# A change to a kernel

A Trainium2 kernel in raw Bass. Each change is traced through the code before it is run; then its result is given, and at the end why.

## The inputs

From the reference program:

~~~python
kernel_name = 'mk_macaron_d1_jaxref_r4_a1d12e'
_drawn_inputs = setup_inputs
def setup_inputs(seed: int=0):
    np.random.seed(seed)
    _w = jnp.asarray
    def _L0_attn_setup():
        import jax, jax.numpy as jnp
        import numpy as np
        D_MODEL = 512
        key = jax.random.key(seed)
        kx, kw, kb = jax.random.split(key, 3)
        B, T, D = (4, 1024, D_MODEL)
        x = jax.random.normal(kx, (B, T, D), dtype=jnp.float32)
        scale = 1.0 / np.sqrt(D)
        W = jax.random.uniform(kw, (D, 3 * D), dtype=jnp.float32, minval=-scale, maxval=scale)
        b = jax.random.uniform(kb, (3 * D,), dtype=jnp.float32, minval=-scale, maxval=scale)
        return {'x': x, 'W': W, 'b': b}
    _L0_attn_in = _L0_attn_setup()
    def _L0_ffn_setup():
        import jax, jax.numpy as jnp
        import numpy as np
        EPS = 1e-06
        Q_B = 128.0
        def layer_norm(x):
            mean = jnp.mean(x, axis=-1, keepdims=True)
            var = jnp.var(x, axis=-1, keepdims=True)
            return (x - mean) / jnp.sqrt(var + EPS)
        def absmax_quant(x):
            gamma = jnp.max(jnp.abs(x), axis=-1, keepdims=True)
            x_hat = jnp.clip(x * Q_B / gamma, -Q_B + EPS, Q_B - EPS)
            return x_hat * gamma / Q_B
        def ternarize_weights(w):
            gamma = jnp.mean(jnp.abs(w))
            return jnp.sign(jnp.round(w / (gamma + EPS))) * gamma
        def bitlinear(x, w):
            xn = layer_norm(x)
            x_hat = xn + jax.lax.stop_gradient(absmax_quant(xn) - xn)
            w_hat = w + jax.lax.stop_gradient(ternarize_weights(w) - w)
            return jnp.einsum('bsd,od->bso', x_hat, w_hat)
        key = jax.random.key(seed)
        k1, k2, k3 = jax.random.split(key, 3)
        B, S, D = (4, 512, 512)
        x = jax.random.normal(k1, (B, S, D), dtype=jnp.float32)
        w_fc = jax.random.normal(k2, (4 * D, D), dtype=jnp.float32) / np.sqrt(D)
        w_proj = jax.random.normal(k3, (D, 4 * D), dtype=jnp.float32) / np.sqrt(4 * D)
        return {'x': x, 'w_fc': w_fc, 'w_proj': w_proj}
    _L0_ffn_in = _L0_ffn_setup()
    _d = {'L0_attn_x': _L0_attn_in['x'], 'L0_attn_W': _L0_attn_in['W'], 'L0_attn_b': _L0_attn_in['b'], 'L0_ffn_w_fc': _L0_ffn_in['w_fc'], 'L0_ffn_w_proj': _L0_ffn_in['w_proj']}
    _x0 = _d['L0_attn_x']
    _d['L0_attn_x'] = jax.random.normal(jax.random.fold_in(jax.random.key(seed), 1), (2, 2048, 512), dtype=_x0.dtype)
    del _x0
    return _d
def setup_inputs(seed=0):
    import zlib
    import numpy as np
    out = dict(_drawn_inputs(seed))
    spreads = {}
    factors = {'L0_attn_b': 8.0}
    for name, (base, spread) in spreads.items():
        noise = np.random.default_rng([zlib.crc32(name.encode()), seed]).standard_normal(out[name].shape)
        drawn = base * np.exp(spread * noise) if base else spread * noise
        out[name] = jnp.asarray(drawn.astype(out[name].dtype))
    for name, factor in factors.items():
        out[name] = (out[name] * factor).astype(out[name].dtype)
    return out
~~~

## The kernel

This version passes the check below. Parts that the changes do not touch are left out, as marked.

~~~python
from contextlib import ExitStack
import concourse.bass as bass
from concourse import mybir
F32 = mybir.dt.float32
F16 = mybir.dt.float16
ALU = mybir.AluOpType
ACT = mybir.ActivationFunctionType
AX = mybir.AxisListType
P = 128
EPS_LN = 1e-5
EPS_BIT = 1e-6
XS = 2048.0
# ... lines 13 to 15 left out
def wait(eng, sem, value):
    if isinstance(value, int) and value <= 0:
        return
    eng.wait_ge(sem, value)
def macaron_kernel(nc, x, WT, W, b, wfT, wpT, out):
    NB, T, D = x.shape
    F = wfT.shape[1]
    DC = D // P
    FB = F // P
    SUB = 4
    TOK = SUB * P
    NT = NB * T // TOK
    TPB = T // TOK
    RING = 4
    LAG = 4
    STEPS = FB
# ... lines 32 to 39 left out
    with ExitStack() as ctx:
# ... lines 41 to 44 left out
        X = sb("X", [P, NS, D])
        wf = sb("wf", [P, DC, F], F16)
        wp = sb("wp", [P, FB, D], F16)
# ... lines 48 to 51 left out
        sq = sb("sq", [P, RING, TOK])
        Gacc = sb("Gacc", [P, DC, D])
        acc1 = sb("acc1", [P, TOK])
# ... lines 55 to 69 left out
        gf = region(6144, 2048).rearrange("p (r t) -> p r t", r=4)
# ... lines 71 to 82 left out
        wp_st = [X[:, 2 * SUB:4 * SUB, :], region(2048, 4096).rearrange("p (c d) -> p c d", d=D)]
# ... lines 84 to 91 left out
        ve, pw, rz, zz, rf = (small(n, SUB) for n in ("ve", "pw", "rz", "zz", "rf"))
        veA, pwA = small("veA", SUB), small("pwA", SUB)
# ... lines 94 to 97 left out
        absum = small("absum", 2, 5)
# ... lines 99 to 112 left out
        A = [bank(f"A{s}") for s in range(SUB)]
# ... lines 114 to 117 left out
        s_wp = [sem(f"wp_loaded{c}") for c in range(4)]
# ... lines 119 to 122 left out
        abs_dve, abs_act = sem("abs_dve"), sem("abs_act")
# ... lines 124 to 131 left out
        ln_stat, ln_aggr, ln_pre, ln_pow, ln_r, ln_v, ln_hi, ln_lo = (
            {k: sem(f"{n}{k}") for k in "FAQ"} for n in
            ("ln_stat", "ln_aggr", "ln_pre", "ln_pow", "ln_r", "ln_v", "ln_hi", "ln_lo"))
        ln_mean = {k: sem(f"ln_mean{k}") for k in "FA"}
        t_ready, t_saved = sem("t_ready"), sem("t_saved")
        h_ready, gelu_done, sq_done, hi_done, lo_done, acc_done, acc_one, proj_done = (
            sem(n) for n in ("h_ready", "gelu_done", "sq_done", "hi_done", "lo_done", "acc_done",
                             "acc_one", "proj_done"))
# ... lines 140 to 157 left out
        def _(sp):
# ... lines 159 to 164 left out
            for c in range(4):
                sp.dma_start(wp_st[c // 2][:, 4 * (c % 2):4 * (c % 2) + 4, :],
                             wp_v[:, 4 * c:4 * c + 4, :]).then_inc(s_wp[c], 16)
# ... lines 168 to 186 left out
                    if c >= 2:
                        sp.wait_ge(gu_saved, 2 * (DC * o + c - 1))
                        sp.wait_ge(mw_prod, 3 * (DC * o + c - 1))
                    sp.dma_start(Wst[c % 2], W_v[:, DC - 1 - c, :].rearrange("p (j d) -> p j d", j=3)
                                 ).then_inc(s_wst[c % 2], 16)
            with sp.Fori(0, NT - 1) as m:
                sp.wait_ge(x_sub, SUB * (m + NT + 1))
                sp.dma_start(out_v[:, bass.ts(m, SUB), :], X[:, bass.ts(m, SUB), :]).then_inc(out_stored, 16)
            for s in range(SUB):
                r = (NT - 1) * SUB + s
                sp.wait_ge(x_sub, SUB * (2 * NT - 1) + s + 1)
                sp.dma_start(out_v[:, r, :], X[:, r, :]).then_inc(out_stored, 16)
            sp.wait_ge(out_stored, 16 * (NT - 1 + SUB))
        @block.gpsimd
        def _(pool):
            nc.gpsimd.memset(half[:], -0.5).then_inc(const_ready, 1)
            nc.gpsimd.memset(ones32[:], 1.0).then_inc(const_ready, 1)
            nc.gpsimd.memset(ones16[:], 1.0).then_inc(const_ready, 1)
            nc.gpsimd.memset(id32[:], 0.0).then_inc(const_ready, 1)
            nc.gpsimd.memset(id16[:], 0.0).then_inc(const_ready, 1)
            pool.wait_ge(const_ready, 5)
            for m in (id32, id16):
                nc.gpsimd.affine_select(out=m[:], in_=m[:], compare_op=ALU.not_equal, fill=1.0, base=0,
                                        pattern=[[-1, P]], channel_multiplier=1).then_inc(const_ready, 1)
# ... lines 211 to 221 stand in the diff
                    for i in range(3):
                        pool.wait_ge(mw_prod, 3 * (DC * o + g) + i + 1)
                        if g > 1:
                            pool.wait_ge(mw_ready, 3 * ((DC - 1) * o + g - 2) + i + 1)
                        nc.gpsimd.tensor_tensor(mu_sum[i], mu_sum[i], mu_term[i], ALU.add).then_inc(mw_ready, 1)
            rsqrt(pw, ve, ln_pre["F"], ln_pow["F"], 0)
            tile(0, False, True)
            with pool.Fori(1, TPB + 1) as n:
                tile(n, True, True)
            quad(0)
            rsqrt(ip, prod, red_chain, s_pow, 0, RC)
# ... lines 233 to 245 stand in the diff
            def transposes(i, k, src, sm_lo, dst_bank, done, chunk=0):
                ps = dst_bank[:].bitcast(F16).rearrange("p (h c t) -> p h c t", h=2, c=DC)
                pe.wait_ge(sm_lo, SUB * k + i + 1)
                for h in range(2):
                    for c in range(DC):
                        last = nc.tensor.transpose(ps[:, h, c, :], src[:, h, i, c * P:(c + 1) * P], id16[:])
                last.then_inc(done, 1)
            def fc(n, b):
                B = FB * n + b
                wait(pe, gelu_done, B - 1)
                for c in range(DC):
                    for h in range(2):
                        last = nc.tensor.matmul(H[b % 2][:], wf[:, c, b * P:(b + 1) * P], xT[:, h, c, :],
                                                start=(c == 0 and h == 0), stop=(c == DC - 1 and h == 1))
                last.then_inc(h_ready, 1)
            def proj(n, b):
                pe.wait_ge(lo_done, FB * n + b + 1)
                if b == 0:
                    wait(pe, x_sub, SUB * n)
                for s in range(SUB):
                    for h in range(2):
                        last = nc.tensor.matmul(A[s][:], G2[:, b % LAG, h, s * P:(s + 1) * P], wp[:, b, :],
                                                start=(b == 0 and h == 0), stop=(b == FB - 1 and h == 1))
                    if b == FB - 1:
                        last.then_inc(p_sub, 1)
                if b < FB - 1:
                    last.then_inc(proj_done, 1)
            def gram(n, m):
                if m == 0:
                    pe.wait_ge(ln_lo["A"], SUB * n)
# ... lines 276 to 308 left out
            def tile(n, with_gram, with_q, nxt, hooks=None):
                n_has_q[0] = with_q
                if with_q:
# ... lines 312 to 315 left out
                for b in range(LAG):
# ... lines 317 to 321 left out
                    if with_q and b in (1, 2):
                        q_product(n, b - 1)
                for b in range(LAG, STEPS):
# ... lines 325 to 330 left out
                    if with_q:
                        if b in (5, 6):
                            q_transpose(n, b - 3)
                        if b in (7, 8):
                            q_product(n, b - 5)
                    if with_gram and 10 <= b < 14:
                        if hooks and b == 10:
                            pe.wait_ge(u_saved, 8)
                        gram(n, b - 10)
                for i in range(SUB):
                    if hooks and i == 0:
                        pe.wait_ge(tern_p, 4)
                    if i == 3:
                        stats(n, nxt)
                    proj(n, FB - LAG + i)
                    if nxt and i < 2:
                        if i == 0:
                            if with_gram:
                                pe.wait_ge(gram_saved, DC * n)
                            if with_q:
                                pe.wait_ge(q_mul, SUB * (n - (NT - 2)))
                            if hooks:
                                pe.wait_ge(tsum_saved, 1)
                        else:
                            pe.wait_ge(gelu_done, FB * (n + 1))
                        for j in (2 * i, 2 * i + 1):
# ... lines 357 to 362 stand in the diff
                    for s in range(SUB):
                        last = nc.tensor.matmul(S[0][:, SUB * j + s:SUB * j + s + 1], a[:, s * P:(s + 1) * P],
                                                ones32[:, 0:1], start=True, stop=True)
                last.then_inc(stat_ready, 1)
            def quad(o, n):
                pe.wait_ge(g_lo, DC * (o + 1))
                pe.wait_ge(t_saved, SUB * (n + 2))
                pe.wait_ge(post_step, POST * n + 4)
                for h in range(2):
                    ps = S[h][:].bitcast(F16)
                    k = 0
                    for i in range(DC - 1):
                        for j in range(i + 1, DC):
                            last = nc.tensor.transpose(ps[:, k * P:(k + 1) * P], GH[:, h, i, j * P:(j + 1) * P],
                                                       id16[:])
                            k += 1
                    last.then_inc(gt_ready, 1)
                for g in range(DC):
                    m = DC - 1 - g
                    if g == 1:
                        pe.wait_ge(gt_saved, 2 * (o + 1))
                    for j, r in ((1, 0), (0, 1)):
                        r += 2 if g % 2 == 0 else 0
                        if g >= 2:
# ... lines 387 to 401 left out
                    a = sums[:, r, :] if r < 4 else more[:, r - 4, :]
                    for c in range(DC):
                        last = nc.tensor.matmul(H[0][:, DC * r + c:DC * r + c + 1], a[:, c * P:(c + 1) * P],
                                                ones32[:, 0:1], start=True, stop=True)
                last.then_inc(red_ready, 1)
                pe.wait_ge(red_saved, o + 1)
            def rows(o, n):
                pe.wait_ge(t_saved, SUB * (n + 2))
                pe.wait_ge(post_step, POST * n + 4)
                for j in range(2):
                    pe.wait_ge(s_diag, 2 * o + j + 1)
                    for c in range(DC):
                        last = nc.tensor.matmul(S[j][:, c * P:(c + 1) * P], ones32[:], diag[:, j, c, :],
                                                start=True, stop=True)
                    last.then_inc(s_row, 1)
                pe.wait_ge(s_saved, 2 * (o + 1))
            pe.wait_ge(const_ready, 7)
            for i in range(SUB):
                transposes(i, 0, hl, ln_lo["F"], QB[i], t_ready)
            pe.wait_ge(abs_dve, 3)
            pe.wait_ge(abs_act, 2)
            nc.tensor.matmul(A[1][:, 0:5], ones32[:], absum[:, 0, :], start=True, stop=True
                             ).then_inc(total_ready, 1)
            def first(b):
# ... lines 426 to 432 stand in the diff
                    pe.wait_ge(scal, 7)
                if b == 14:
                    pe.wait_ge(tern_p, 4)
                    for c in range(FB):
                        last = nc.tensor.matmul(S[1][:], ones16[:], wp[:, c, :], start=(c == 0),
# ... lines 438 to 445 stand in the diff
                        else:
                            pe.wait_ge(t_saved, 2 * SUB)
                            pe.wait_ge(post_step, 4)
                        ps = S[i % 2][:].bitcast(F16).rearrange("p (h c t) -> p h c t", h=2, c=DC)
                        for h in range(2):
                            for c in range(DC):
                                last = nc.tensor.transpose(ps[:, h, c, :], ut[:, i % 2, h, c * P:(c + 1) * P],
                                                           id16[:])
                        last.then_inc(u_ready, 1)
            tile(0, False, False, True, first)
            tile(1, True, False, True, second)
            with pe.Fori(2, TPB + 1) as n:
                tile(n, True, False, True)
            quad(0, TPB)
            with pe.Fori(TPB + 1, NT - 1) as n:
                tile(n, True, False, True)
            rows(0, NT - 2)
            with pe.Fori(NT - 1, NT + 1) as n:
                tile(n, True, True, True)
            quad(1, NT)
            with pe.Fori(NT + 1, NT + 3) as n:
                tile(n, False, True, True)
            rows(1, NT + 2)
            with pe.Fori(NT + 3, 2 * NT - 1) as n:
# ... lines 470 to 472 left out
        def _(act):
            def ln_wait(kind, k, half, before=None):
                if half:
                    act.wait_ge(ln_lo[kind], SUB * k + 2)
                else:
                    if kind == "F":
                        act.wait_ge(ln_r["F"], 4 * (k + 1))
                    elif kind == "A":
                        act.wait_ge(ln_r["A"], 2 * (k + 1))
                    if before:
                        act.wait_ge(*before)
            def ln_rows(kind, k, t, dst, half):
                buf = ub if kind == "Q" else vb
                for s in (2 * half, 2 * half + 1):
                    if kind == "F":
                        nb, r = nbF[:, s:s + 1], rf[:, s:s + 1]
                    else:
                        nb, r = nbA[:, bass.ds(SUB * t + s, 1)], rA[:, bass.ds(SUB * t + s, 1)]
                    nc.scalar.activation(buf[:, s % 2, :], X[:, SUB * t + s, :], ACT.Identity, bias=nb, scale=r
                                         ).then_inc(ln_v[kind], 1)
                for s in (2 * half, 2 * half + 1):
                    act.wait_ge(ln_v[kind], SUB * k + s + 1)
                    nc.scalar.activation(dst[:, 0, s, :], buf[:, s % 2, :], ACT.Copy).then_inc(ln_hi[kind], 1)
            def save_transposed(i, k, dst, ready, done):
                act.wait_ge(ready, SUB * k + i + 1)
                nc.scalar.activation(dst, QB[i][:].bitcast(F16).rearrange("p (h c t) -> p h c t", h=2, c=DC),
                                     ACT.Copy).then_inc(done, 1)
            def save_q(m, s):
                act.wait_ge(qt_ready, SUB * m + s + 1)
                if s >= 2:
                    act.wait_ge(q_ready, SUB * m + s - 1)
                nc.scalar.activation(qT[:, s % 2], S[s % 2][:].bitcast(F16).rearrange(
                    "p (h c t) -> p h c t", h=2, c=DC), ACT.Copy).then_inc(qt_saved, 1)
            def gelu(n, b):
# ... lines 507 to 512 stand in the diff
                B = FB * n + b
                act.wait_ge(gelu_done, B + 1)
                if b >= LAG:
                    act.wait_ge(proj_done, (FB - 1) * n + b - LAG + 1)
                else:
                    wait(act, p_sub, SUB * n)
                nc.scalar.activation(G2[:, b % LAG, 0, :], gf[:, b % RING, :], ACT.Copy, scale=kap[:, 0:1]
                                     ).then_inc(hi_done, 1)
                wait(act, acc_done, B - RING + 1)
                if rows:
                    kind, k, t, dst, half, before = rows
                    ln_wait(kind, k, half, before)
                nc.scalar.activation(sq[:, b % RING, :], gf[:, b % RING, :], ACT.Square).then_inc(sq_done, 1)
            def tile(n, with_gram, with_q, nxt, hooks=None, next_q=True):
                m = n - (NT - 1)
                t = n + 1 - NT if with_q else n + 1
                for b in range(STEPS + 1):
                    if with_q and b == 0:
                        save_q(m, 0)
                        save_q(m, 1)
                    if b < STEPS:
                        gelu(n, b)
                    rows = []
                    if with_q and next_q and b in (10, 12):
                        rows = ["Q", m + 1, m + 1, hlQ, (b - 10) // 2, (q_saved, SUB * (m + 1))]
                    if with_gram and b in (4, 6):
                        rows = ["A", n - 1, n - 1, hlA, (b - 4) // 2, (ln_lo["F"], SUB * (n + 1))]
                    if nxt and b in (11, 13):
                        rows = ["F", n + 1, t, hl, (b - 11) // 2,
                                (ln_lo["A"], SUB * n) if with_gram else (ln_lo["F"], SUB * (n + 1))]
                    if b:
                        split(n, b - 1, rows)
                    if rows:
                        ln_rows(*rows[:-1])
                    if hooks:
                        hooks(b)
                    if with_q:
                        if b in (6, 7):
                            save_q(m, b - 4)
                if nxt:
                    for i in range(SUB):
                        if i == 0:
                            act.wait_ge(h_ready, FB * (n + 1))
                        save_transposed(i, n + 1, xT[:, :, :, i * P:(i + 1) * P], t_ready, t_saved)
            act.wait_ge(const_ready, 1)
            nc.scalar.activation(warm[:], half[:, 0:1], ACT.Gelu)
            dump = qT[:].rearrange("p a h c t -> p (a h c t)")
            sums_done = [0]
            def abs_sum(src, dst, view=dump):
                wait(act, abs_act, sums_done[0])
                nc.scalar.activation(view, src, ACT.Abs, accum_out=dst).then_inc(abs_act, 1)
                sums_done[0] += 1
            def abs_sum_p(c):
                act.wait_ge(s_wp[c], 16)
                abs_sum(wp_st[c // 2][:, 4 * (c % 2):4 * (c % 2) + 4, :], absum[:, 1, c:c + 1],
                        dump.rearrange("p (c d) -> p c d", d=D))
            act.wait_ge(s_x[0], 16)
            ln_wait("F", 0, 0)
            ln_rows("F", 0, 0, hl, 0)
            act.wait_ge(s_wf[1], 16)
            abs_sum(wf_st[:, 1, :], absum[:, 0, 1:2])
            ln_wait("F", 0, 1)
            ln_rows("F", 0, 0, hl, 1)
            act.wait_ge(s_wf[3], 16)
            abs_sum(wf_st[:, 3, F // 2:F], absum[:, 0, 4:5], dump[:, 0:F // 2])
            for i in range(SUB):
                save_transposed(i, 0, xT[:, :, :, i * P:(i + 1) * P], t_ready, t_saved)
            abs_sum_p(0)
# ... lines 581 to 602 stand in the diff
                    act.wait_ge(s_x[2], 16)
            tile(0, False, False, True, first)
            tile(1, True, False, True, second)
            for t in range(3, NT):
                act.wait_ge(s_x[t], 16)
            with act.Fori(2, TPB + 1) as n:
                tile(n, True, False, True)
            def quad(o):
                act.wait_ge(gt_ready, 2 * o + 1)
                k = 0
                for i in range(DC - 1):
                    w = DC - 1 - i
                    last = nc.scalar.activation(
                        GH[:, 0, i + 1:DC, i * P:(i + 1) * P],
                        S[0][:].bitcast(F16)[:, k * P:(k + w) * P].rearrange("p (c d) -> p c d", c=w), ACT.Copy)
                    k += w
                last.then_inc(gt_saved, 1)
                for g in range(DC):
                    m = DC - 1 - g
                    if g == 0:
                        act.wait_ge(mu_saved, TPB * (o + 1))
                        act.wait_ge(ln_lo["F"], SUB * (TPB * (o + 1) + 2))
                    act.wait_ge(s_wst[g % 2], 16 * (2 * o + g // 2 + 1))
                    for i, j in enumerate((1, 2, 0)):
# ... lines 627 to 646 left out
        def _(dve):
# ... lines 648 to 650 left out
            def ln_var(kind, k, t):
# ... lines 652 to 654 left out
                V.tensor_tensor(msum[:], stats[:, :, 1], stats[:, :, 4], ALU.add).then_inc(ln_aggr[kind], 1)
                V.tensor_tensor(mdif[:], stats[:, :, 1], stats[:, :, 4], ALU.subtract).then_inc(ln_aggr[kind], 1)
                V.tensor_tensor(vsum[:], stats[:, :, 2], stats[:, :, 5], ALU.add).then_inc(ln_aggr[kind], 1)
# ... lines 658 to 663 left out
                V.tensor_tensor(vtot[:], vsum[:], vdif[:], ALU.add).then_inc(ln_aggr[kind], 1)
                dve.wait_ge(ln_aggr[kind], A0 + 5)
                if kind == "A":
                    V.tensor_scalar(veA[:], vtot[:], 1.0 / D, EPS_LN, ALU.mult, ALU.add).then_inc(ln_pre["A"], 1)
                else:
                    V.tensor_scalar(ve[:], vtot[:], (1.0 + EPS_BIT) / D, EPS_LN * EPS_BIT, ALU.mult, ALU.add
                                    ).then_inc(ln_pre["F"], 1)
                    V.reciprocal(rz[:], vtot[:]).then_inc(ln_r["F"], 1)
            def ln_scale(kind, k, t):
                if kind == "A":
                    dve.wait_ge(ln_pow["A"], k + 1)
                    V.tensor_scalar(rA[:, bass.ts(t, SUB)], pwA[:], XS, None, ALU.mult).then_inc(ln_r["A"], 1)
                    dve.wait_ge(ln_r["A"], 2 * k + 1)
                    dve.wait_ge(ln_mean["A"], k + 1)
                    V.scalar_tensor_tensor(nbA[:, bass.ts(t, SUB)], mA[:], -1.0, rA[:, bass.ts(t, SUB)],
                                           ALU.mult, ALU.mult).then_inc(ln_r["A"], 1)
                else:
                    dve.wait_ge(ln_r["F"], 4 * k + 1)
                    V.tensor_tensor(zz[:], rz[:], vtot[:], ALU.mult).then_inc(ln_r["F"], 1)
                    dve.wait_ge(ln_r["F"], 4 * k + 2)
                    dve.wait_ge(ln_pow["F"], k + 1)
                    V.scalar_tensor_tensor(rf[:], pw[:], XS, zz[:], ALU.mult, ALU.mult).then_inc(ln_r["F"], 1)
                    dve.wait_ge(ln_r["F"], 4 * k + 3)
                    dve.wait_ge(ln_mean["F"], k + 1)
                    V.scalar_tensor_tensor(nbF[:], mF[:], -1.0, rf[:], ALU.mult, ALU.mult).then_inc(ln_r["F"], 1)
            def ln_low(kind, k, s, dst):
                buf = ub if kind == "Q" else vb
                dve.wait_ge(ln_hi[kind], SUB * k + s + 1)
                dve.wait_ge(ln_v[kind], SUB * k + s + 1)
                V.tensor_tensor(dst[:, 1, s, :], buf[:, s % 2, :], dst[:, 0, s, :], ALU.subtract
                                ).then_inc(ln_lo[kind], 1)
            def ln_lows(kind, k, half, dst):
                ln_low(kind, k, 2 * half, dst)
                ln_low(kind, k, 2 * half + 1, dst)
            def hidden(n, b):
                B = FB * n + b
# ... lines 700 to 710 stand in the diff
                else:
                    dve.wait_ge(acc_done, B)
                    V.tensor_tensor(acc2[:], acc2[:], sq[:, b % RING, :], ALU.add).then_inc(acc_done, 1)
            def post_scalars(n):
                P0 = POST * n
                dve.wait_ge(stat_ready, n + 1)
                V.tensor_scalar(negm[:], S[0][:, 0:SUB], -1.0 / F, None, ALU.mult).then_inc(post_step, 1)
                V.tensor_scalar(negmk[:], S[0][:, 0:SUB], -1.0 / F, kap[:, 0:1], ALU.mult, ALU.mult
                                ).then_inc(post_step, 1)
                dve.wait_ge(post_step, P0 + 1)
                V.tensor_tensor(m2[:], negm[:], negm[:], ALU.mult).then_inc(post_step, 1)
                dve.wait_ge(post_step, P0 + 3)
                V.scalar_tensor_tensor(var[:], S[0][:, SUB:2 * SUB], 1.0 / F, m2[:], ALU.mult, ALU.subtract
                                       ).then_inc(post_step, 1)
                dve.wait_ge(post_step, P0 + 4)
                V.tensor_scalar(veP[:], var[:], 0.0, EPS_BIT, ALU.max, ALU.add).then_inc(post_pre, 1)
                V.tensor_scalar(varc[:], var[:], 0.0, None, ALU.max).then_inc(post_step, 1)
                dve.wait_ge(post_step, P0 + 5)
                V.reciprocal(rzP[:], varc[:]).then_inc(post_step, 1)
                dve.wait_ge(post_step, P0 + 6)
                V.tensor_tensor(zP[:], rzP[:], varc[:], ALU.mult).then_inc(post_step, 1)
            def post_rows(n, t):
                dve.wait_ge(post_step, POST * n + 7)
                dve.wait_ge(post_pow, n + 1)
# ... lines 735 to 739 left out
                for s in range(SUB):
                    row = SUB * t + s
                    V.scalar_tensor_tensor(X[:, row, :], Tsum[:], nmc[:, s:s + 1], X[:, row, :],
                                           ALU.mult, ALU.add).then_inc(x_pre, 1)
                post_product(n, t, 0)
            def post_product(n, t, pair):
                for s in (2 * pair, 2 * pair + 1):
# ... lines 747 to 749 left out
                    V.scalar_tensor_tensor(X[:, row, :], A[s][:], cP[:, s:s + 1], X[:, row, :],
                                           ALU.mult, ALU.add).then_inc(x_sub, 1)
            def gram_add(n, m):
                dve.wait_ge(gram_ready, DC * (n - 1) + m + 1)
                w = D - m * P
                if m == DC - 1:
                    V.scalar_tensor_tensor(mu[:], S[m % 2][:, 256:256 + DC], TS / XS, mu[:],
                                           ALU.mult, ALU.add).then_inc(mu_saved, 1)
                V.scalar_tensor_tensor(Gacc[:, m, m * P:D], S[m % 2][:, 0:w], GS / XS / XS, Gacc[:, m, m * P:D],
                                       ALU.mult, ALU.add).then_inc(gram_saved, 1)
            def q_add_rows(n, s):
# ... lines 761 to 767 left out
                V.tensor_tensor(X[:, row, :], X[:, row, :], Brow, ALU.add).then_inc(q_add, 1)
                dve.wait_ge(q_mul, k + 1)
                dve.wait_ge(q_add, k + 1)
                V.tensor_tensor(X[:, row, :], X[:, row, :], ub[:, s % 2, :], ALU.add).then_inc(q_saved, 1)
            def tile(n, with_gram, with_q, nxt, hooks=None, next_q=True, post=True):
                m = n - (NT - 1)
                t = n + 1 - NT if with_q else n + 1
                t_last = n - 1 if with_gram else n - 1 - NT
                if post:
                    post_rows(n - 1, t_last)
                for b in range(STEPS):
                    if with_gram and b < 2:
                        dve.wait_ge(x_sub, SUB * (n - 1) + 2 * (b + 1))
                    if with_q and b in (5, 9):
                        dve.wait_ge(q_saved, SUB * m + (2 if b == 5 else 4))
                    if nxt and b == 10:
                        ln_scale("F", n + 1, t)
                    hidden(n, b)
                    if post and b == 0:
                        post_product(n - 1, t_last, 1)
                    if hooks:
                        hooks(b)
                    if with_q:
                        if next_q and b in (10, 12):
                            ln_lows("Q", m + 1, (b - 10) // 2, hlQ)
                        if b in (2, 3, 7, 8):
                            q_add_rows(n, (2, 3, 7, 8).index(b))
                    if with_gram:
                        if b < 2:
                            for s in (2 * b, 2 * b + 1):
                                ln_stats("A", n - 1, s, SUB * (n - 1) + s)
                        if b == 1:
                            ln_var("A", n - 1, n - 1)
                        if b == 2:
                            ln_scale("A", n - 1, n - 1)
                        if b in (4, 6):
                            ln_lows("A", n - 1, (b - 4) // 2, hlA)
                        if 10 <= b < 14:
                            gram_add(n, b - 10)
                    if nxt:
                        s01, s23 = (5, 9) if with_q else (7, 8)
                        if b in (s01, s23):
                            for s in ((0, 1) if b == s01 else (2, 3)):
                                ln_stats("F", n + 1, s, SUB * t + s)
                        if b == s23:
                            ln_var("F", n + 1, t)
                        if b in (11, 13):
                            ln_lows("F", n + 1, (b - 11) // 2, hl)
                post_scalars(n)
# ... lines 817 to 827 left out
            def ternary_p(i):
                ternary(1, wp_st[i // 2][:, 4 * (i % 2):4 * (i % 2) + 4, :], wp[:, 4 * i:4 * i + 4, :], low16, tern_p)
            def abs_sum(c, a, w, k):
                dve.wait_ge(s_wf[c], 16)
                V.tensor_reduce(absum[:, 0, k:k + 1], wf_st[:, c, a:a + w], AX.X, ALU.add,
                                apply_absolute_value=True).then_inc(abs_dve, 1)
            dve.wait_ge(s_x[0], 16)
            for s in range(SUB):
                ln_stats("F", 0, s, s)
            ln_var("F", 0, 0)
            abs_sum(0, 0, F, 0)
            ln_scale("F", 0, 0)
            V.memset(Gacc[:], 0.0).then_inc(g_zero, 1)
            V.memset(mu[:], 0.0).then_inc(g_zero, 1)
            ln_lows("F", 0, 0, hl)
            abs_sum(2, 0, F, 2)
            ln_lows("F", 0, 1, hl)
            abs_sum(3, 0, F // 2, 3)
            dve.wait_ge(total_ready, 1)
            V.tensor_reduce(gam[:, 0:1], A[1][:, 0:5], AX.X, ALU.add).then_inc(scal, 1)
            dve.wait_ge(scal, 1)
            V.tensor_scalar(gam[:, 0:1], gam[:, 0:1], 1.0 / (D * F), None, ALU.mult).then_inc(scal, 1)
            dve.wait_ge(scal, 2)
            V.tensor_scalar(theta[:, 0, 0:1], gam[:, 0:1], EPS_BIT, 0.5, ALU.add, ALU.mult).then_inc(thr_f, 1)
            V.tensor_scalar(theta[:, 0, 1:2], gam[:, 0:1], EPS_BIT, -0.5, ALU.add, ALU.mult).then_inc(thr_f, 1)
            V.tensor_scalar(hscale[:], gam[:, 0:1], 1.0 / XS, None, ALU.mult).then_inc(scal, 1)
            V.tensor_scalar(kinv[:], gam[:, 0:1], 1.0 / 64, None, ALU.mult).then_inc(scal, 1)
            dve.wait_ge(scal, 4)
            V.reciprocal(kap[:], kinv[:]).then_inc(scal, 1)
            V.tensor_scalar(cs[:], gam[:, 0:1], 0.5 / 64, None, ALU.mult).then_inc(scal, 1)
            dve.wait_ge(thr_f, 2)
            ternary_f(0, P)
# ... lines 860 to 865 stand in the diff
                    dve.wait_ge(scal, 7)
                    V.tensor_scalar(gam[:, 1:2], gam[:, 1:2], 1.0 / (D * F), None, ALU.mult).then_inc(scal, 1)
                    dve.wait_ge(scal, 8)
                    V.tensor_scalar(theta[:, 1, 0:1], gam[:, 1:2], EPS_BIT, 0.5, ALU.add, ALU.mult
                                    ).then_inc(thr_p, 1)
                    V.tensor_scalar(theta[:, 1, 1:2], gam[:, 1:2], EPS_BIT, -0.5, ALU.add, ALU.mult
                                    ).then_inc(thr_p, 1)
                    V.tensor_tensor(cs[:], cs[:], gam[:, 1:2], ALU.mult).then_inc(thr_p, 1)
                    dve.wait_ge(thr_p, 3)
                if b in (2, 6, 9, 11):
                    ternary_p((2, 6, 9, 11).index(b))
                if b in (4, 7):
                    ternary_f(8 * P if b == 4 else 12 * P, 4 * P)
                if b == 6:
                    dve.wait_ge(s_x[1], 16)
                if b in (12, 14):
                    dve.wait_ge(s_WT, 16)
                    r = slice(0, 4) if b == 12 else slice(4, 8)
                    V.tensor_reduce(acol[:, r], WT_st[:, r, :], AX.X, ALU.max, apply_absolute_value=True
                                    ).then_inc(u_chain, 1)
                if b == 14:
                    dve.wait_ge(tsum_ready, 1)
                    V.tensor_copy(Tsum[:], S[1][:]).then_inc(tsum_saved, 1)
            def second(b):
                if b == 0:
                    dve.wait_ge(s_b, 16)
                    V.tensor_reduce(babs[:], bcol[:, 0:8].rearrange("p (c a) -> p c a", a=1), AX.X, ALU.max,
                                    apply_absolute_value=True).then_inc(u_chain, 1)
                    dve.wait_ge(u_chain, 3)
                    V.tensor_tensor(acol[:], acol[:], babs[:], ALU.max).then_inc(u_chain, 1)
                    dve.wait_ge(u_chain, 4)
                    V.reciprocal(ra[:], acol[:]).then_inc(u_chain, 1)
# ... lines 898 to 905 stand in the diff
                if b == 6:
                    dve.wait_ge(s_x[2], 16)
            tile(0, False, False, True, first, post=False)
            dve.wait_ge(g_zero, 2)
            dve.wait_ge(tsum_saved, 1)
            tile(1, True, False, True, second)
            for t in range(3, NT):
                dve.wait_ge(s_x[t], 16)
            with dve.Fori(2, TPB + 1) as n:
                tile(n, True, False, True)
            def quad(o, n):
                dve.wait_ge(gram_saved, DC * TPB * (o + 1))
                for m in range(DC):
                    V.tensor_copy(GH[:, 0, m, m * P:D], Gacc[:, m, m * P:D]).then_inc(g_hi, 1)
                for m in range(DC):
                    dve.wait_ge(g_hi, DC * o + m + 1)
                    V.tensor_tensor(GH[:, 1, m, m * P:D], Gacc[:, m, m * P:D], GH[:, 0, m, m * P:D],
                                    ALU.subtract).then_inc(g_lo, 1)
                dve.wait_ge(gt_ready, 2 * (o + 1))
                k = 0
                for i in range(DC - 1):
                    w = DC - 1 - i
                    last = V.tensor_copy(GH[:, 1, i + 1:DC, i * P:(i + 1) * P],
                                         S[1][:].bitcast(F16)[:, k * P:(k + w) * P].rearrange("p (c d) -> p c d", c=w))
# ... lines 930 to 933 left out
                for g in range(DC):
# ... lines 935 to 944 left out
                    else:
# ... lines 946 to 949 left out
                        V.tensor_tensor(sums[:, 0, :], sums[:, 0, :], term[0], ALU.add).then_inc(qd, 1)
# ... lines 951 to 953 left out
                        V.tensor_tensor(sums[:, 1, :], sums[:, 1, :], term[1], ALU.add).then_inc(qd, 1)
                        dve.wait_ge(gu_saved, 2 * (DC * o + g) + 2)
                        V.tensor_tensor(sums[:, 2, :], sums[:, 2, :], term[2], ALU.add).then_inc(qd, 1)
# ... lines 957 to 962 left out
            def quad_scale(o):
# ... lines 964 to 978 left out
                chain(V.scalar_tensor_tensor(k1[:], n_k, float(T * TS), mk, ALU.mult, ALU.add))
                chain(V.tensor_tensor(mq, mq, r_q, ALU.mult))
                chain(V.scalar_tensor_tensor(q1[:], n_q, float(T * TS), mq, ALU.mult, ALU.add))
                chain(V.tensor_tensor(kk[:], bk, mk, ALU.mult))
                chain(V.tensor_tensor(kk[:], kk[:], kk_, ALU.add))
                chain(V.tensor_tensor(qq[:], bq, mq, ALU.mult))
                chain(V.tensor_tensor(qq[:], qq[:], qq_, ALU.add))
                chain(V.tensor_tensor(k2[:], bk, k1[:], ALU.mult))
                chain(V.tensor_tensor(kk[:], kk[:], k2[:], ALU.add))
                chain(V.tensor_tensor(q2[:], bq, q1[:], ALU.mult))
                chain(V.tensor_tensor(qq[:], qq[:], q2[:], ALU.add))
# ... lines 990 to 993 left out
                chain_v(V.tensor_tensor(kv[:], kv[:], kv_, ALU.add))
                chain_v(V.tensor_tensor(k2[:], n_k, mv, ALU.mult))
                chain_v(V.tensor_tensor(kv[:], kv[:], k2[:], ALU.add))
# ... lines 997 to 1048 left out
~~~

## The check

Each version is built for the chip and then run in the instruction-level simulator with its race detector on. The run must end, and the outputs must be finite and agree with the reference within bounds. A version can fail by a data race, a semaphore race, a deadlock, NaN or inf, wrong values, a read of memory that it has not written, or a refusal by the build. The simulator fills memory that was never written with NaN and refuses most reads of bytes that still belong to an earlier tile.

## Change 1, to the kernel above

~~~diff
--- before.py
+++ after.py
@@ -211,11 +211,18 @@
             def rsqrt(dst, src, pre, done, k, per=1):
                 pool.wait_ge(pre, per * (k + 1))
                 nc.gpsimd.tensor_tensor(dst[:], src[:], half[:], ALU.pow).then_inc(done, 1)
-            def tile(n, gram, nxt):
-                if gram:
-                    rsqrt(pwA, veA, ln_pre["A"], ln_pow["A"], n - 1)
-                if nxt:
-                    rsqrt(pw, ve, ln_pre["F"], ln_pow["F"], n + 1)
+            def tile(n, gram, nxt, with_q=False):
+                for b in range(STEPS):
+                    if b:
+                        pool.wait_ge(gelu_done, FB * n + b + 1)
+                        if b > 1:
+                            pool.wait_ge(acc_one, (FB - 1) * n + b - 1)
+                        nc.gpsimd.tensor_tensor(acc1[:], acc1[:] if b > 1 else gf[:, 0, :], gf[:, b % RING, :],
+                                                ALU.add).then_inc(acc_one, 1)
+                    if gram and b == 1:
+                        rsqrt(pwA, veA, ln_pre["A"], ln_pow["A"], n - 1)
+                    if nxt and b == (9 if with_q else 8):
+                        rsqrt(pw, ve, ln_pre["F"], ln_pow["F"], n + 1)
                 rsqrt(pwP, veP, post_pre, post_pow, n)
             def quad(o):
                 for g in range(1, DC):
@@ -233,13 +240,13 @@
             with pool.Fori(TPB + 1, NT - 1) as n:
                 tile(n, True, True)
             with pool.Fori(NT - 1, NT + 1) as n:
-                tile(n, True, True)
+                tile(n, True, True, True)
             quad(1)
             rsqrt(ip, prod, red_chain, s_pow, 1, RC)
             with pool.Fori(NT + 1, NT + 3) as n:
-                tile(n, False, True)
+                tile(n, False, True, True)
             with pool.Fori(NT + 3, 2 * NT - 1) as n:
-                tile(n, False, True)
+                tile(n, False, True, True)
             tile(2 * NT - 1, False, False)
         @block.tensor
         def _(pe):
@@ -357,6 +364,7 @@
                             transposes(j, n + 1, hl, ln_lo["F"], QB[j], t_ready)
             def stats(n, nxt):
                 pe.wait_ge(acc_done, FB * (n + 1))
+                pe.wait_ge(acc_one, (FB - 1) * (n + 1))
                 if nxt:
                     pe.wait_ge(t_saved, SUB * (n + 1) + 1)
                 for j, a in enumerate((acc1, acc2)):
@@ -426,7 +434,8 @@
                 if b < 2 or b % 4 == 0:
                     pe.wait_ge(tern_f, b // 4 + 2 if b else 1)
                 if b == 3:
-                    pe.wait_ge(abs_act, 6)
+                    pe.wait_ge(abs_act, 5)
+                    pe.wait_ge(abs_dve, 4)
                     nc.tensor.matmul(A[0][:, 0:4], ones32[:], absum[:, 1, 0:4], start=True, stop=True
                                      ).then_inc(total_ready, 1)
                 if b == 4:
@@ -438,8 +447,8 @@
                                                 stop=(c == FB - 1))
                     last.then_inc(tsum_ready, 1)
             def second(b):
-                if b in (4, 6, 8, 10):
-                    for i in (b - 4, b - 3):
+                if b in (5, 7, 9, 10):
+                    for i in ((b - 5, b - 4) if b < 10 else (6, 7)):
                         pe.wait_ge(u_lo, i + 1)
                         if i >= 2:
                             pe.wait_ge(u_saved, i - 1)
@@ -507,6 +516,7 @@
                 B = FB * n + b
                 act.wait_ge(h_ready, B + 1)
                 wait(act, acc_done, B - RING + 1)
+                wait(act, acc_one, (FB - 1) * n + (max(b - RING, 1) if b >= RING else b - RING + 1))
                 nc.scalar.activation(gf[:, b % RING, :], H[b % 2][:], ACT.Gelu, scale=hscale[:, 0:1]
                                      ).then_inc(gelu_done, 1)
             def split(n, b, rows):
@@ -581,22 +591,22 @@
             abs_sum_p(1)
             act.wait_ge(scal, 5)
             def first(b):
-                if b in (1, 2):
-                    abs_sum_p(b + 1)
+                if b == 1:
+                    abs_sum_p(2)
                 if b == 10:
                     act.wait_ge(s_x[1], 16)
             def second(b):
-                if b in (3, 5, 7, 9):
-                    for i in (b - 3, b - 2):
+                if b in (4, 6, 8, 9):
+                    for i in ((b - 4, b - 3) if b < 9 else (6, 7)):
                         j, cc = i // 4, i % 4
                         act.wait_ge(u_ready, i + 1)
                         nc.scalar.activation(U[:, j, :, :, cc * P:(cc + 1) * P],
                                              S[i % 2][:].bitcast(F16).rearrange("p (h c t) -> p h c t", h=2, c=DC),
                                              ACT.Copy).then_inc(u_saved, 1)
-                if b in (1, 3, 5, 7):
-                    if b == 1:
+                if b in (2, 4, 6, 8):
+                    if b == 2:
                         act.wait_ge(u_scale, 1)
-                    for i in (b - 1, b):
+                    for i in (b - 2, b - 1):
                         nc.scalar.activation(ut[:, i % 2, 0, :], WT_st[:, i, :], ACT.Copy, scale=raS[:, i:i + 1]
                                              ).then_inc(u_hi, 1)
                 if b == 10:
@@ -700,11 +710,6 @@
                 dve.wait_ge(hi_done, B + 1)
                 V.scalar_tensor_tensor(G2[:, b % LAG, 1, :], gf[:, b % RING, :], kap[:, 0:1], G2[:, b % LAG, 0, :],
                                        ALU.mult, ALU.subtract).then_inc(lo_done, 1)
-                if b == 0:
-                    V.tensor_copy(acc1[:], gf[:, 0, :]).then_inc(acc_one, 1)
-                else:
-                    dve.wait_ge(acc_one, B)
-                    V.tensor_tensor(acc1[:], acc1[:], gf[:, b % RING, :], ALU.add).then_inc(acc_one, 1)
                 dve.wait_ge(sq_done, B + 1)
                 if b == 0:
                     V.tensor_copy(acc2[:], sq[:, 0, :]).then_inc(acc_done, 1)
@@ -860,6 +865,10 @@
             ternary_f(P, 3 * P)
             ternary_f(4 * P, 4 * P)
             def first(b):
+                if b == 0:
+                    dve.wait_ge(s_wp[3], 16)
+                    V.tensor_reduce(absum[:, 1, 3:4], wp_st[1][:, 4:8, :], AX.XY, ALU.add,
+                                    apply_absolute_value=True).then_inc(abs_dve, 1)
                 if b == 2:
                     dve.wait_ge(total_ready, 2)
                     V.tensor_reduce(gam[:, 1:2], A[0][:, 0:4], AX.X, ALU.add).then_inc(scal, 1)
@@ -898,8 +907,8 @@
                     dve.wait_ge(u_chain, 5)
                     V.tensor_scalar(raS[:], ra[:], US, None, ALU.mult).then_inc(u_scale, 1)
                     V.tensor_tensor(bn[:], bcol[:, 0:8], ra[:], ALU.mult).then_inc(u_chain, 1)
-                if b in (1, 3, 5, 7):
-                    for i in (b - 1, b):
+                if b in (2, 4, 6, 8):
+                    for i in (b - 2, b - 1):
                         dve.wait_ge(u_hi, i + 1)
                         V.scalar_tensor_tensor(ut[:, i % 2, 1, :], WT_st[:, i, :], raS[:, i:i + 1],
                                                ut[:, i % 2, 0, :], ALU.mult, ALU.subtract).then_inc(u_lo, 1)
~~~

### Trace

1. Inventory, in diff order.
- Pool `tile`: new 15-step chain on `acc1` reading `gf`, semaphores `gelu_done`, `acc_one`; the A and F `rsqrt` calls move to b=1 and b=8 or 9.
- Pool loops from NT-1 pass `with_q=True`.
- PE `stats`: extra wait on `acc_one`.
- PE `first` b=3: `abs_act` 6 becomes 5, plus `abs_dve` 4.
- PE `second`: transposes at b=5,7,9,10.
- ACT `gelu`: extra wait on `acc_one`.
- ACT `first`: only `abs_sum_p(2)`. ACT `second`: casts at 2,4,6,8; saves at 4,6,8,9.
- DVE `hidden`: `acc1` work removed.
- DVE `first` b=0: XY abs-reduce of `wp_st[1][:, 4:8, :]` into `absum[:, 1, 3:4]`.
- DVE `second`: low halves at 2,4,6,8.

2. Chain values. T=2048, NB=2, so NT=8, TPB=4, FB=16. Step b=1 computes `gf[:, 0, :]` + `gf[:, 1, :]` after `gelu_done` 16n+2, which covers both slots, because ACT is FIFO. Step b=2 waits `acc_one` 15n+1, the increment of step 1. Step 15 waits 15n+14 and leaves 15(n+1). `stats` waits exactly 15(n+1). The sum has all 16 terms in the old order. The last tile, n=15, ends at 240.

3. Can gelu overwrite a slot Pool still reads? In the tile, b=4 reuses slot 0, read by step 1: `max(b - RING, 1)` = 1, correct. b=5 reuses slot 1, also step 1: value 1. b=9 needs step 5: value 5. b=15 needs step 11: value 11. Across tiles, b=0 of tile n reuses slot 0, last read by step 12 of tile n-1, count 15(n-1)+12 = 15n-3, and `b - RING + 1` = -3. b=3 gives 15n, step 15. For n=0 these values are at most 0 and `wait` skips them. The DVE reads stay covered by `acc_done`. Closed by that formula.

4. Can step 1 of tile n overwrite `acc1` while the stats matmuls of tile n-1 read it? No `stat_ready` wait stands in the Pool tile. Ahead of it on Pool stands `rsqrt(pwP, veP, post_pre, post_pow, n)` of tile n-1, which waits `post_pre` n; DVE gives it in `post_scalars(n-1)` after `stat_ready` n, which the last stats matmul raises. Ordered. The Trainium skill warns that consecutive Pool instructions are not a barrier between Q7 cores; here every core works on its own partitions, and each dependent step waits on `acc_one` besides.

5. Legality: `gf`, `acc1` are fp32 SBUF tiles, 512 elements per partition, and a Pool `tensor_tensor` add in SBUF is already used in `quad`. No PSUM operand is involved.

6. Can the new Pool order deadlock with the rsqrt calls? A: Pool blocks after step 1 on `ln_pre["A"]`, raised by DVE at its b=1 after `hidden(n, 1)`; that needs ACT only up to `split(n, 1)` at ACT b=2, while `gelu(n, 6)` is the first to need step 2. DVE then waits `ln_pow["A"]` at b=2. No cycle. F: DVE runs `ln_var` at b=8 (9 with q), needing ACT `split` 8 (9), hence `gelu` 9 (10), which need `acc_one` +5 (+6). Pool has passed step 8 (9) there. DVE's `ln_scale` is at b=10. The flag matches `s23`; PE's loops have with_q from NT-1, as Pool's do.

7. End of tile: PE `stats` needs Pool step 15, which needs gelu 15, which needs step 11. The post rsqrt then follows `post_scalars`. `gelu(n+1, 5)` needs step 1 of n+1, after that rsqrt; DVE's `post_scalars(n)` needs PE stats and ACT's `save_transposed` at the end of tile n, none from later gelus. Closed.

8. Pool's `quad` and `rsqrt(ip, ...)` sit before tile TPB+1, and `gelu(TPB+1, 5)` now needs Pool. The place of `quad_scale` on DVE is left out. For o=0 the old code already needed that Pool rsqrt before `ln_scale("A")` at DVE b=2, and hidden 0 to 2 need gelus only up to 3, before the new dependency bites. For o=1 the old code had slack until b=10; PE's `red_saved` wait precedes tile NT+1, and both quads use the same function. No printed line opens a cycle.

9. Could quad scratch overwrite `gf` while step 15 reads? ACT's quad starts at `gt_ready`, after PE waited `post_step` +4, itself after stats and `acc_one`. DVE's follows `post_scalars`. Ordered.

10. Abs sums. ACT counts: 2 for wf, then p0, p1 make 4, `abs_sum_p(2)` makes 5. DVE: three plus the new one, 4. PE waits 5 and 4 before reading `absum[:, 1, 0:4]`. Column 3 is written by DVE before its `abs_dve` increment. PE's early wait of 3 is met by in-order DVE increments, and the fourth writes another row. DVE waits `s_wp[3]` 16 itself; `ternary_p` of chunks 0 to 2 follows `total_ready` 2, behind ACT's waits. The input is [P,4,512]; XY reduces both free dims to one value for [P,1]. DVE reaches hook 0 before its hook 2 needs `total_ready`. Any SP wait on `abs_act` would be in left-out lines.

11. `second`, slot reuse. `ut[:, i % 2]`: ACT at b=4 first saves 0,1 (waiting `u_ready` 1,2), then casts 2,3; b=6 saves 2,3 then casts 4,5; b=8 saves 4,5 then casts 6,7; b=9 saves 6,7. Each cast follows the transpose that read its slot.

12. Is there a cycle among hooks? ACT b=4 waits PE hook 5, which needs `u_lo` 2 from DVE hook 2 (`hidden(1,2)`, split 2 at ACT b=3) and `u_hi` 2 from ACT hook 2. `fc(1,5)` needs gelu 3, done. ACT b=8 waits PE hook 9, needing `u_lo` 6 from DVE hook 6 and split 6. ACT b=9 waits PE hook 10, needing `u_lo` 8 from DVE hook 8, whose `hidden(1,8)` needs split 8, issued at ACT b=9 before the hook. PE's i=7 needs `u_saved` 6, from ACT b=8. Acyclic.

13. PE at b=10 also waits `u_saved` 8 before gram. If the hook came after gram this would hang. After the gram call the loop body ends, so the hook call lies in the left-out lines before it; transposes 6,7 are issued first. `S` is free for gram after `u_saved` 8. Closed.

14. Weighing: no fault is met. The riskiest new access is Pool's read of `gf[:, b % RING, :]` against ACT's gelu rewrite, closed by the `acc_one` wait in `gelu`; the `acc1` rewrite is closed through `post_pre`. What remains is left-out lines (`quad_scale(1)` place, SP waits) and the builder's view of the XY reduce. The forecast is a pass.

Verdict before the run: it passes the check (chance of passing: 84 in 100).

### Result

The version passed the check.

## Why change 1 passed

A near version deadlocked:

~~~text
DeadlockException: Deadlock detected!
simulate(): machine quiescent with 26 timeline(s) still parked — deadlock:
  core 0 I-1864: parked on SemWait { wait: SyncWait { sync_type: semaphore, id: 167, ant_name: Some("gelu_done"), wait_mode: sem_ge_reg, wait_value: None, wait_reg: Some("PE_tmp_1861") }, receive_overhead_ns: 29 }
  core 0 I-201: parked on SemWait { wait: SyncWait { sync_type: semaphore, id: 167, ant_name: Some("gelu_done"), wait_mode: sem_ge_reg, wait_value: None, wait_reg: Some("Pool_tmp_198") }, receive_overhead_ns: 35 }
[cut]
~~~

From that version to this one:

~~~diff
--- before.py
+++ after.py
@@ -518,5 +518,4 @@
                 wait(act, acc_done, B - RING + 1)
                 wait(act, acc_one, (FB - 1) * n + (max(b - RING, 1) if b >= RING else b - RING + 1))
-                wait(act, acc_one, B - RING + 1)
                 nc.scalar.activation(gf[:, b % RING, :], H[b % 2][:], ACT.Gelu, scale=hscale[:, 0:1]
                                      ).then_inc(gelu_done, 1)
~~~

The easiest place to break is the pace of `acc_one`. Pool raises it only for b=1 to 15, so 15 per tile, while `gelu_done` and `acc_done` rise 16 per tile. The rule comes from the code: ACT may wait only for a Pool step whose `gf` inputs ACT has already issued. `wait(act, acc_one, (FB - 1) * n + (max(b - RING, 1) if b >= RING else b - RING + 1))` keeps to it. b=4 asks for 15n+1, b=15 for 15n+11, and b=0 for 15n-3, which is step 12 of the tile before, the last reader of slot 0.

The near version also had `wait(act, acc_one, B - RING + 1)`, that is 16n+b-3. Before `gelu(n, b)` with b of at least 1, Pool can have reached only 15n+b-1, so the extra wait can be met only up to n=2. At n=3, b=0 it asks 45 and finds 45. At b=1 it asks 46, but Pool's step 1 waits `gelu_done` 50 while ACT has given 49. The message shows Pool and PE parked on `gelu_done`, which fits: likely Pool at 50, and PE in `fc(3, 3)`, also at 50. The printed part names no ACT wait, but the removed line is the only difference.

On a chip. No chip run of this version is shown, and a pass in the simulator leaves that open.

The trace in hindsight. The forecast was right. Step 3 decided it, with step 2: the count of 15(n+1) per tile and the gelu targets 1, 1, 5 and 11 for b=4, 5, 9 and 15, plus 15n-3 and 15n across the tile edge, all recount correctly. Steps 6 and 7 rightly place those targets behind what Pool can have reached, the property the near version lost.

Steps 8 and 13 rested partly on left-out lines: where `quad_scale(1)` is called, and the hook call ahead of `gram` in PE's tile. Step 10 left SP's waits open, and step 14 the builder's view of the XY reduce. The pass settles these for the build and simulator only.

To carry over. When an accumulation moves to another engine and its first copy is dropped, recount its semaphore per tile (15 here, not 16) and check every wait on it at a later tile, such as n=3, since a target with the wrong stride can still be met in the first tiles.
